# A change to a kernel

A Trainium2 kernel in raw Bass. Each change is traced through the code before it is run; then its result is given, and at the end why.

## The inputs

From the reference program:

~~~python
kernel_name = 'mk_hybrid_d1_jaxref_r8_308b24'
~~~

The reference program's inputs, by name, type and shape:

~~~text
L0_attn_a_x: float32 [4, 1024, 128]
L0_attn_a_w_qkv: float32 [128, 384]
L0_attn_a_w_proj: float32 [128, 128]
L0_attn_b_wq: float32 [128, 128]
L0_attn_b_bq: float32 [128]
L0_attn_b_wk: float32 [128, 128]
L0_attn_b_bk: float32 [128]
L0_attn_b_wv: float32 [128, 128]
L0_attn_b_bv: float32 [128]
L0_attn_b_wo: float32 [128, 128]
L0_attn_b_bo: float32 [128]
L0_attn_b_rot_cos: float32 [512, 4]
L0_attn_b_rot_sin: float32 [512, 4]
L0_ffn_router_w: float32 [8, 128]
L0_ffn_w1_all: float32 [8, 128, 128]
L0_ffn_w2_all: float32 [8, 128, 128]
~~~

## The kernel

This version passes the check below. Parts that the changes do not touch are left out, as marked.

~~~python
from contextlib import ExitStack
import numpy as np
import concourse.bass as bass
from concourse import mybir
F32 = mybir.dt.float32
BF16 = mybir.dt.bfloat16
U32 = mybir.dt.uint32
ALU = mybir.AluOpType
ACT = mybir.ActivationFunctionType
AX = mybir.AxisListType
P = 128
BATCH, T, C = 4, 1024, 128
HEADS = 16
D = C // HEADS
TOKENS = BATCH * T
TILES = TOKENS // P
CHUNK = 512
CT = CHUNK // P
CHUNKS = TOKENS // CHUNK
EXPERTS = 8
EPS = 1e-5
SCALE = float(np.float32(D) ** np.float32(-0.5))
PARTS = 3
MROW = 96
KROWS = MROW + PARTS
QUAD = 4
QUADS = HEADS // QUAD
KB = T // P
HT = T // HEADS
VW = D + 1
NEG = -1.0e30
SCORE_SLOTS = 4
WEIGHT_GROUPS = 2
MAX_SLOTS = 3
def flat(n):
# ... lines 36 to 84 stand in the diff
    FULL_FROM = 0 if rope else 2
    STORES = 16 * 2 * PARTS
    with ExitStack() as ctx:
        def sb(n, shape, dt):
            return ctx.enter_context(nc.sbuf_tensor(f"{name}_{n}", shape, dt))
        def psum(n, shape, dt=F32):
# ... lines 91 to 99 stand in the diff
        rest = sb("rest", [P, 2, 2, CHUNK], F32)
        parts = sb("parts", [P, 2, 2, PARTS * CHUNK], BF16)
# ... lines 102 to 109 stand in the diff
        taken = sem("taken")
        v_ready = sem("v_ready")
        v_stored = sem("v_stored")
        full_ready = sem("full_ready")
        part1 = sem("part1")
        rest1 = sem("rest1")
        part2 = sem("part2")
        part3 = sem("part3")
        rows_set = sem("rows_set")
        stored = [sem(f"stored{p}") for p in range(2)]
        block = ctx.enter_context(nc.Block())
        @block.sync
        def _(sp):
            for p in range(2):
                sp.sem_inc(stored[p], 16)
            def steps(i, k):
                p = k % 2
                sp.wait_ge(part3, i * 4 + (2 * k + 2 + 4))
                for s in range(2):
                    for r in range(PARTS):
                        src = parts[:, p, s, r * CHUNK:(r + 1) * CHUNK]
                        if rope:
                            dst = qk_parts[s][r][:, bass.ds(i * (2 * CHUNK) + k * CHUNK, CHUNK)]
                        else:
                            dst = qk_parts[s][r].rearrange("h p t -> p h t")[
                                :, bass.ds(i * (2 * CHUNK // HT) + k * (CHUNK // HT), CHUNK // HT), :]
                            src = src.rearrange("p (h t) -> p h t", t=HT)
                        sp.dma_start(dst, src).then_inc(stored[p], 16)
            chunks(sp, steps)
            for p in range(2):
# ... lines 140 to 145 stand in the diff
                pool.wait_ge(rows_set, len(q_rows) + len(k_rows) + n)
                pool.memset(buf[MROW:KROWS, :], 1.0).then_inc(rows_set, 1)
# ... lines 148 to 168 stand in the diff
                for s in range(2):
                    act.wait_ge(rest1, i * 4 + (2 * k + s + 1))
                    act.copy(parts[:, k % 2, s, CHUNK:2 * CHUNK], rest[:, k % 2, s, :]).then_inc(part2, 1)
# ... lines 172 to 179 stand in the diff
                             psV[:, p, :].rearrange("p (a d) -> p a d", d=D)).then_inc(v_stored, 1)
                act.wait_ge(stored[p], i * STORES + (k // 2 * STORES + 16))
# ... lines 182 to 190 stand in the diff
            if rope:
                dve.sem_inc(taken, NJ)
# ... lines 193 to 213 stand in the diff
                        half = slice(p * CHUNK, (p + 1) * CHUNK)
                        for w, (to, table) in enumerate(((full, W["cos"]), (turned, W["sin"]))):
                            dve.wait_ge(projected, i * (2 * NJ) + (NJ * k + 2 * s + w + 1))
                            dve.tensor_tensor(to[:, p, s, :], psJ[:, 2 * s + w, :], table[:, half],
                                              ALU.mult).then_inc(taken, 1)
                    else:
                        dve.wait_ge(projected, i * (2 * NJ) + (NJ * k + s + 1))
                        if s == 0:
                            dve.tensor_scalar(full[:, p, s, :], psJ[:, s, :], W["gain"], W["gain_bq"],
                                              ALU.mult, ALU.add).then_inc(full_ready, 1)
# ... lines 224 to 266 stand in the diff
                        mm = pe.matmul(psV[:, p, flat(u)], xT[:, p, flat(u)], W["v"], start=True, stop=True)
                else:
                    wv = W["v"].rearrange("c (kb g d) -> c g kb d", g=2, d=D)
                    for h in range(CHUNK // HT):
                        for g in range(2):
                            mm = pe.matmul(psV[g * HT:(g + 1) * HT, p, h * HT:(h + 1) * HT],
                                           xT[:, p, h * HT:(h + 1) * HT], wv[:, g], start=True, stop=True)
                mm.then_inc(v_ready, 1)
            chunks(pe, steps)
def feed_forward(nc, outer, name, X, W, ident, out_dma):
    with ExitStack() as ctx:
        def sb(n, shape, dt):
            return ctx.enter_context(nc.sbuf_tensor(f"{name}_{n}", shape, dt))
        def psum(n, shape, dt=F32):
            return ctx.enter_context(nc.psum_tensor(f"{name}_{n}", shape, dt))
# ... lines 282 to 291 stand in the diff
        logits = sb("logits", [P, CT, E], F32)
        top = sb("top", [P, CT, 8], F32)
        top_at = sb("top_at", [P, CT, 8], U32)
        at = sb("at", [P, CT, 2], F32)
        gap = sb("gap", [P, CT], F32)
        egap = sb("egap", [P, CT], F32)
        esum = sb("esum", [P, CT], F32)
        prob = sb("prob", [P, CT, 2], F32)
        chosen = sb("chosen", [P, 2, CT, E], F32)
# ... lines 301 to 310 stand in the diff
        gate_step = sem("gate_step")
        GATE_STEPS = 18
        gap_ready = sem("gap_ready")
        egap_ready = sem("egap_ready")
        h_ready = sem("h_ready")
        relued = sem("relued")
        hidden_ready = sem("hidden_ready")
# ... lines 318 to 324 stand in the diff
            def _(sp):
                def steps(i, k):
                    sp.wait_ge(added, i * (2 * E * CT) + ((k + 1) * E * CT + CT * YS))
# ... lines 328 to 338 stand in the diff
            def exp_gap(i, k):
# ... lines 340 to 346 stand in the diff
            exp_gap(0, 0)
            def steps(i, k):
                for e in range(E):
# ... lines 350 to 370 stand in the diff
                base = i * (2 * GATE_STEPS) + GATE_STEPS * k
                dve.wait_ge(routed, i * 2 + (k + 1))
# ... lines 373 to 379 stand in the diff
                dve.tensor_tensor(gap[:, :], top[:, :, 1], top[:, :, 0], ALU.subtract).then_inc(gap_ready, 1)
                for u in range(CT):
                    dve.max_index(top_at[:, u, :], top[:, u, :], logits[:, u, :]).then_inc(gate_step, 1)
                dve.wait_ge(gate_step, base + 9)
                dve.tensor_copy(at[:, :, :], top_at[:, :, 0:2]).then_inc(gate_step, 1)
                dve.wait_ge(gate_step, base + 10)
                for c in range(2):
                    dve.tensor_tensor(chosen[:, c, :, :], W["iota"], wide(at[:, :, c]),
                                      ALU.is_equal).then_inc(gate_step, 1)
            def weigh(i, k):
                base = i * (2 * GATE_STEPS) + GATE_STEPS * k
                dve.wait_ge(egap_ready, i * 2 + (k + 1))
                dve.tensor_scalar(esum[:, :], egap[:, :], 1.0, None, ALU.add).then_inc(gate_step, 1)
                dve.wait_ge(gate_step, base + 13)
                dve.reciprocal(prob[:, :, 0], esum[:, :]).then_inc(gate_step, 1)
                dve.wait_ge(gate_step, base + 14)
                dve.tensor_tensor(prob[:, :, 1], prob[:, :, 0], egap[:, :], ALU.mult).then_inc(gate_step, 1)
                dve.wait_ge(gate_step, base + 15)
                for c in range(2):
                    dve.tensor_tensor(chosen[:, c, :, :], chosen[:, c, :, :], wide(prob[:, :, c]),
                                      ALU.mult).then_inc(gate_step, 1)
                dve.wait_ge(gate_step, base + 17)
# ... lines 402 to 413 stand in the diff
                    dve.wait_ge(added, i * (2 * E * CT) + (n * CT + CT * YS))
                    for u in range(CT):
# ... lines 416 to 433 stand in the diff
                for u in range(CT):
                    mm = pe.matmul(psR[:, u * E:(u + 1) * E], xT[:, k % 2, flat(u)], W["router"],
                                   start=True, stop=True)
                mm.then_inc(routed, 1)
            def outputs(i, n):
                pe.wait_ge(hidden_ready, i * (2 * E) + (n + 1 + 2))
                pe.wait_ge(added, i * (2 * E * CT) + (n * CT + CT))
                for u in range(CT):
                    mm = pe.matmul(psY[:, n % YS, flat(u)], hidden[:, n % HS, flat(u)], W["w2"][:, n % E, :],
                                   start=True, stop=True)
                mm.then_inc(y_ready, 1)
            transpose(0, 0)
            route(0, 0)
            def steps(i, k):
# ... lines 448 to 460 stand in the diff
                outputs(0, n)
USES = ("max", "turn_max", "turn_out", "turn_batch", "project")
def uses(steps):
    return sum(s[0] in USES for s in steps)
def max_units(causal):
    units = []
    for qt in range(KB):
        keys = P * (qt + 1) if causal else T
        for half in range(-(-keys // CHUNK)):
            n = min(CHUNK, keys - CHUNK * half)
            heads = min(QUAD, CHUNK // n) if n != 3 * P else 1
            for j in range(0, QUAD, heads):
                units.append((j, heads, qt, half, n, causal and CHUNK * half + n == keys))
    return units
def quad_steps(causal, previous, project, ahead):
    lead = 0.34 if causal else 0.22
    lag = 6 if causal else 4
    groups = [(h, kb) for h in range(2) for kb in range(4 * (h + 1) if causal else KB)]
    first_half = QUAD * sum(h == 0 for h, _ in groups)
    costs = [CHUNK - (max(0, P * kb - CHUNK * h) if causal else 0) for h, kb in groups]
    units = max_units(causal)
    at = [0.0]
    for u in units:
        at.append(at[-1] + u[1] * u[4] + 40)
    at = [x / at[-1] for x in at]
    steps, done, turn_at = [], 0.0, None
    following = [(1, k, at[k] - lead) for k in range(len(units))] + [(2, k, at[k] + 1 - lead) for k in range(len(units))]
    following = [f for f in following if f[0] <= ahead and 0 <= f[2] < 1]
    for g, (h, kb) in enumerate(groups):
        for j in range(QUAD):
# ... lines 491 to 493 left out
            while following and following[0][2] < done - 1e-9:
                by, k, _ = following.pop(0)
# ... lines 496 to 513 left out
def first_steps(causal):
    steps = [("max", 0, k) for k in range(len(max_units(causal)))]
# ... lines 516 to 518 left out
class Round:
    def __init__(self, plans, base, per_round):
        self.plans, self.base, self.per_round = plans, base, per_round
        self.start = {r: sum(uses(plans[x]) for x in plans if x < r) for r in plans}
# ... lines 523 to 527 left out
        at = self.start[r] + use
# ... lines 529 to 531 left out
def attend(nc, outer, name, causal, X, V, Q, K, qk_parts, w_out, bias_out, ident, ident_bf, mask, x_dram, max_dram):
    with ExitStack() as ctx:
        def sb(n, shape, dt):
            return ctx.enter_context(nc.sbuf_tensor(f"{name}_{n}", shape, dt))
        def psum(n, shape, dt=F32):
            return ctx.enter_context(nc.psum_tensor(f"{name}_{n}", shape, dt))
        def sem(n):
            return outer.enter_context(nc.semaphore(f"{name}_{n}"))
# ... lines 540 to 555 left out
        loaded = [sem(f"loaded{s}") for s in range(QUADS)]
# ... lines 557 to 571 left out
        x_loaded = sem("x_loaded")
        x_biased = sem("x_biased")
        passed = sem("passed")
        units = max_units(causal)
        groups = [s for s in quad_steps(causal, False, False, 0) if s[0] == "weigh"]
# ... lines 577 to 586 left out
        first = Round({0: first_plan}, 0, 0)
# ... lines 588 to 604 left out
        block = ctx.enter_context(nc.Block())
        @block.sync
        def _(sp):
            def load(b, q):
                for i in range(PARTS):
                    for j in range(PARTS):
                        for s, buf in enumerate((Q[q], K[q])):
# ... lines 612 to 620 left out
                            sp.dma_start(dst, src).then_inc(loaded[q], 16)
            load(0, 0)
            load(0, 1)
            if x_dram is not None:
                sp.dma_start(x_dram.rearrange("(t p) c -> p t c", p=P),
                             X[:, :].rearrange("p (t c) -> p t c", c=C)).then_inc(x_stored, 16)
                sp.wait_ge(x_stored, 16)
                for b in range(BATCH):
                    for g in range(2):
                        sp.dma_start(X[g * HT:(g + 1) * HT, b * KB * C:(b + 1) * KB * C]
                                     .rearrange("p (k c) -> p k c", c=C),
                                     x_order(x_dram, b, g)).then_inc(x_loaded, 16)
            def quad(rnd, b, r):
                if rnd.base:
                    sp.wait_ge(a_ready, rnd.ready(b, r, 0))
# ... lines 636 to 638 left out
                for step in rnd.plans[r]:
                    use += step[0] in USES
                    if step[0] == "turn_max":
                        sp.wait_ge(a_free, rnd.ready(b, r, use))
# ... lines 643 to 645 left out
                        sp.wait_ge(rows_stored, b * (16 * QUADS) + 16 * (r + step[1] + 1))
# ... lines 647 to 650 left out
        def _(pool):
# ... lines 652 to 660 left out
            def split_maxima(b, r):
# ... lines 662 to 667 left out
                pool.tensor_tensor(max_rest[:, s, :], neg_max[:, s, :], max_parts[:, s, 0, :],
                                   ALU.subtract).then_inc(max_step, 1)
# ... lines 670 to 673 left out
                pool.tensor_tensor(max_parts[:, s, 2, :], max_rest[:, s, :], max_parts[:, s, 1, :],
                                   ALU.subtract).then_inc(max_step, 1)
            copy_values(0, 0)
            def quad(rnd, b, r):
# ... lines 678 to 694 left out
                if rnd is first and x_dram is not None:
                    pool.wait_ge(x_loaded, 16 * 2 * BATCH)
# ... lines 697 to 702 left out
        def _(act):
            act.sem_inc(exp_done, SCORE_SLOTS)
            act.sem_inc(out_copied, 1)
            def copy_out(rnd, b, r, h, back):
                act.wait_ge(c_done, b * (QUADS * G) + ((r - back) * G + (G if h else G_HALF) + WEIGHT_GROUPS))
                if rnd.base:
                    act.wait_ge(a_ready, rnd.ready(b, r, 0))
                act.copy(out_T[:, h, :], psO[:, :]).then_inc(out_copied, 1)
            def quad(rnd, b, r):
                unit = 0
                if rnd is end and r == QUADS:
                    copy_out(rnd, b, r, 1, 1)
                for step in rnd.plans[r]:
                    if step[0] != "scores":
                        continue
                    _, h, kb, j = step
                    n = CHUNK - behind(h, kb)
                    act.wait_ge(b_ready, b * (QUADS * U) + (r * U + unit + 1))
                    if j == 0:
                        act.wait_ge(c_done, b * (QUADS * G) + (r * G + unit // QUAD + 1))
                    act.activation(weights[:, unit % (QUAD * WEIGHT_GROUPS), 0:n],
                                   psB[:, unit % SCORE_SLOTS, 0:n], ACT.Exp, scale=SCALE
                                   ).then_inc(exp_done, 1)
                    if unit == QUAD * (G_HALF + 1):
                        copy_out(rnd, b, r, 0, 0)
                    if unit == 0 and rnd.base:
                        copy_out(rnd, b, r, 1, 1)
                    unit += 1
            rounds(act, quad)
        @block.vector
        def _(dve):
# ... lines 734 to 736 left out
            def quad(rnd, b, r):
                use = 0
                for step in rnd.plans[r]:
# ... lines 740 to 745 left out
                    if kind == "max":
                        s = (r + step[1]) % 2
                        j, heads, qt, half, n, _ = units[step[2]]
# ... lines 749 to 759 left out
                    elif kind == "turn_out":
                        _, h, back = step
                        q = (r - back) % QUADS
                        y = bank.rearrange("p (t j w) -> p t j w", t=CT, j=QUAD)
                        dve.reciprocal(inverse[:, h, :, :], y[:, :, :, D]).then_inc(inverted, 1)
                        dve.wait_ge(inverted, b * (2 * QUADS) + (2 * (r - back) + h + 1))
                        dve.tensor_tensor(
# ... lines 767 to 769 left out
                            ALU.mult).then_inc(a_free, 1)
                    elif kind == "turn_batch":
                        dve.tensor_copy(out_nT[:, step[1], :], bank).then_inc(a_free, 1)
                    elif kind == "project":
# ... lines 774 to 776 left out
                        dve.tensor_tensor(x, x, bank, ALU.add).then_inc(a_free, 1)
            rounds(dve, quad)
        @block.tensor
        def _(pe):
            pe.sem_inc(c_done, WEIGHT_GROUPS)
            pe.wait_ge(set_up, 2)
            def quad(rnd, b, r):
                use = unit = group = diag = 0
                turned = {}
                for step in rnd.plans[r]:
# ... lines 787 to 792 left out
                    if kind == "max":
                        _, by, k = step
                        q = (r + by) % QUADS
                        if k == 0:
                            pe.wait_ge(loaded[q], b * (16 * NLOAD) + 16 * NLOAD * ((r + by) // QUADS + 1))
                        j, heads, qt, half, n, diagonal = units[k]
                        for jj in range(heads):
                            to = bank[:, jj * n:(jj + 1) * n]
# ... lines 801 to 810 left out
                    elif kind == "turn_out":
                        _, h, back = step
# ... lines 813 to 824 left out
                    elif kind == "project":
                        pe.wait_ge(a_free, rnd.ready(b, r, turned[step[1]]))
# ... lines 827 to 830 left out
                    elif kind == "scores":
                        _, h, kb, j = step
# ... lines 833 to 841 left out
                    elif kind == "weigh":
                        _, h, kb = step
# ... lines 844 to 863 left out
def layer(nc, x, w_qkv, w_proj, wq_t, bq, wk_t, bk, wv_t, bv, wo_t, bo, rot_cos, rot_sin, router_t, w1, w2,
          rope_cos, rope_sin, identity, causal_mask, iota, out):
    qk_a = [nc.dram_tensor(f"{n}_parts_a", (PARTS, C, TOKENS), BF16, kind="Internal").ap() for n in "qk"]
# ... lines 867 to 869 left out
    with ExitStack() as ctx:
        def sb(n, shape, dt=F32):
            return ctx.enter_context(nc.sbuf_tensor(n, shape, dt))
        def sem(n):
            return ctx.enter_context(nc.semaphore(n))
        X = sb("X", [P, TILES * C])
        V = sb("V", [P, TILES * HEADS, VW])
        ident = sb("ident", [P, P])
        ident_bf = sb("ident_bf", [P, P], BF16)
        mask = sb("mask", [P, P])
        mask_bf = sb("mask_bf", [P, P], BF16)
        wqkv = sb("wqkv", [P, 3 * C])
        turned = sb("turned_w", [P, 2, HEADS, D])
        wproj = sb("wproj", [P, C])
        wb = sb("wb", [P, 4, C])
        bv_sb = sb("bv_sb", [P, CHUNK])
        bo_sb = sb("bo_sb", [P, C])
        cols = sb("cols", [P, 4])
        squares = sb("squares", [P, 2])
        gains = sb("gains", [P, 2])
        router = sb("router", [P, EXPERTS])
        w1_sb = sb("w1_sb", [P, EXPERTS, C])
        w2_sb = sb("w2_sb", [P, EXPERTS, C])
        iota_sb = sb("iota_sb", [P, CT * EXPERTS])
        Q = [sb(f"Q{s}", [P, QUAD * T], BF16) for s in range(QUADS)]
# ... lines 895 to 937 stand in the diff
        project(nc, ctx, "pb", X, {
            "q": wb[:, 0, :], "k": wb[:, 1, :], "v": wb[:, 2, :], "gain": gains[:, 0:1],
            "gain_bq": gains[:, 1:2], "bk": cols[:, 1:2], "bv": bv_sb[:, :],
        }, V, qk_b, ident[:, :])
        attend(nc, ctx, "ab", False, X, V, Q, K, qk_b, wb[:, 3, :], bo_sb[:, :], ident[:, :], ident_bf[:, :],
               mask_bf[:, :], x_dram, max_dram)
        def store(sp, i, k, signal):
            p = k % 2
            for g in range(2):
                rows = out.rearrange("b (t k g) c -> g t b k c", t=HT, k=KB)[g][
                    :, bass.ds(i + k // 2, 1), CT * p:CT * p + CT, :]
                sp.dma_start(rows, X[g * HT:(g + 1) * HT, bass.ds(i * T + k * CHUNK, CHUNK)]
                             .rearrange("p (o k c) -> p o k c", o=1, c=C)).then_inc(signal, 16)
        feed_forward(nc, ctx, "fb", X, experts, ident[:, :], store)
def kernel(**inputs):
# ... lines 953 to 965 left out
    bv = a("L0_attn_b_bv").reshape(HEADS // 2, 2, 1, D)
    arrays = {
# ... lines 968 to 988 left out
        "iota": np.tile(np.arange(EXPERTS, dtype=np.float32), (P, CT)),
# ... lines 990 to 998 left out
~~~

## The check

Each version is built for the chip and then run in the instruction-level simulator with its race detector on. The run must end, and the outputs must be finite and agree with the reference within bounds. A version can fail by a data race, a semaphore race, a deadlock, NaN or inf, wrong values, a read of memory that it has not written, or a refusal by the build. The simulator fills memory that was never written with NaN and refuses most reads of bytes that still belong to an earlier tile. The race detector takes semaphore waits and drains, with what follows from them, as order. Queue order serves between TensorE's matmuls and transposes, except in the row-tile case below; on another engine it does not order a compute instruction's write after an earlier compute instruction's read, whatever the distance. It also counts as data races, when nothing orders them, two engines on one PSUM bank and 32-partition quadrant, reads included; two matmuls from different row tiles of one tiling mode into one bank and quadrant; and two Pool instructions in which different Q7 cores both read or both write the same 16 partitions, the cores being counted from each operand's start partition. A wait on an engine's compute instruction covers its earlier compute instructions. Most reads of SBUF or PSUM bytes last written under another tensor's name are refused, padding included.

## Change 1, to the kernel above

~~~diff
--- before.py
+++ after.py
@@ -36,49 +36,63 @@
     return slice(n * C, (n + 1) * C)
 def apart(engine, passed):
     engine.sem_inc(passed, 1)
-def layer_norm_stats(nc, sb, sem, X, mv, rstd):
-    stats = sb("stats", [P, TILES, 6], F32)
-    std = sb("std", [P, TILES], F32)
-    stats_done = sem("stats_done")
-    aggr_done = sem("aggr_done")
-    var_ready = sem("var_ready")
-    std_ready = sem("std_ready")
-    rstd_ready = sem("rstd_ready")
-    def vector_part(dve):
-        with dve.Fori(0, TILES // 4) as i:
-            for u in range(4):
-                dve.bn_stats(stats[:, bass.ds(i * 4 + u, 1), :],
-                             X[:, bass.ds(i * (4 * C) + u * C, C)]).then_inc(stats_done, 1)
-        dve.wait_ge(stats_done, TILES)
-        for t in range(TILES):
-            dve.bn_aggr(mv[:, t, :], stats[:, t, :]).then_inc(aggr_done, 1)
-        dve.wait_ge(aggr_done, TILES)
-        dve.tensor_scalar(std[:, :], mv[:, :, 1], EPS, None, ALU.add).then_inc(var_ready, 1)
-        dve.wait_ge(std_ready, 1)
-        dve.reciprocal(rstd[:, :], std[:, :]).then_inc(rstd_ready, 1)
-        dve.wait_ge(rstd_ready, 1)
-    def scalar_part(act):
-        act.wait_ge(var_ready, 1)
-        act.activation(std[:, :], std[:, :], ACT.Sqrt).then_inc(std_ready, 1)
-    return vector_part, scalar_part
-def chunks(engine, steps):
+def chunks(engine, steps, ahead=1):
+    pairs = (CHUNKS - 1 - ahead) // 2
     steps(0, 0)
-    with engine.Fori(0, CHUNKS // 2 - 1) as i:
+    with engine.Fori(0, pairs) as i:
         for k in (1, 2):
             steps(i, k)
-    steps(CHUNKS // 2 - 1, 1)
-def is_first(i, k):
-    return k == 0
-def is_last(i, k):
-    return k == 1 and isinstance(i, int)
+    for k in range(2 * pairs + 1, CHUNKS):
+        steps(0, k)
+def follows(i, k, ahead=1):
+    return not isinstance(i, int) or 2 * i + k + ahead < CHUNKS
 def tile(X, i, k, u):
     return X[:, bass.ds(i * (2 * CHUNK) + (k * CHUNK + u * C), C)]
-def normalise_chunk(dve, xn, X, mv, rstd, i, k, normed):
-    for u in range(CT):
-        t = i * (2 * CT) + (k * CT + u)
-        dve.tensor_scalar(xn[:, k % 2, flat(u)], tile(X, i, k, u), mv[:, bass.ds(t, 1), 0], rstd[:, bass.ds(t, 1)],
-                          ALU.subtract, ALU.mult).then_inc(normed, 1)
-def project(nc, outer, name, X, W, V, qk_parts, ident, q_rows=(), k_rows=()):
+class LayerNorm:
+    def __init__(self, nc, sb, sem, X):
+        self.X = X
+        self.stats = sb("stats", [P, 2, CT, 6], F32)
+        self.mv = sb("mv", [P, 2, CT, 2], F32)
+        self.std = sb("std", [P, 2, CT], F32)
+        self.rstd = sb("rstd", [P, 2, CT], F32)
+        self.xn = sb("xn", [P, 2, CHUNK], F32)
+        self.measured = sem("measured")
+        self.merged = sem("merged")
+        self.var_ready = sem("var_ready")
+        self.std_ready = sem("std_ready")
+        self.rstd_ready = sem("rstd_ready")
+        self.normed = sem("normed")
+    def measure(self, dve, i, k):
+        p = k % 2
+        if k >= 2:
+            dve.wait_ge(self.normed, i * 4 + 2 * (k - 1))
+        for u in range(CT):
+            dve.bn_stats(self.stats[:, p, u, :], tile(self.X, i, k, u)).then_inc(self.measured, 1)
+        dve.wait_ge(self.measured, i * (2 * CT) + CT * (k + 1))
+        apart(dve, self.passed)
+        for u in range(CT):
+            dve.bn_aggr(self.mv[:, p, u, :], self.stats[:, p, u, :]).then_inc(self.merged, 1)
+        dve.wait_ge(self.merged, i * (2 * CT) + CT * (k + 1))
+        dve.tensor_scalar(self.std[:, p, :], self.mv[:, p, :, 1], EPS, None, ALU.add).then_inc(self.var_ready, 1)
+    def root(self, act, i, k):
+        act.wait_ge(self.var_ready, i * 2 + (k + 1))
+        act.activation(self.std[:, k % 2, :], self.std[:, k % 2, :], ACT.Sqrt).then_inc(self.std_ready, 1)
+    def invert(self, dve, i, k):
+        dve.wait_ge(self.std_ready, i * 2 + (k + 1))
+        dve.reciprocal(self.rstd[:, k % 2, :], self.std[:, k % 2, :]).then_inc(self.rstd_ready, 1)
+    def normalise(self, pool, i, k, transposed):
+        p = k % 2
+        pool.wait_ge(self.rstd_ready, i * 2 + (k + 1))
+        if k >= 2:
+            pool.wait_ge(transposed, i * 2 + (k - 1))
+        xn = self.xn[:, p, :].rearrange("p (u c) -> p u c", c=C)
+        x = self.X[:, bass.ds(i * (2 * CHUNK) + k * CHUNK, CHUNK)].rearrange("p (u c) -> p u c", c=C)
+        pool.tensor_tensor(xn, x, self.mv[:, p, :, 0].unsqueeze(2).broadcast_to([P, CT, C]),
+                           ALU.subtract).then_inc(self.normed, 1)
+        pool.wait_ge(self.normed, i * 4 + (2 * k + 1))
+        pool.tensor_tensor(xn, xn, self.rstd[:, p, :].unsqueeze(2).broadcast_to([P, CT, C]),
+                           ALU.mult).then_inc(self.normed, 1)
+def project(nc, outer, name, X, W, V, qk_parts, ident, q_rows=(), k_rows=(), arrivals={}, aside=None):
     rope = "q_turned" in W
     sides = ["q", "q_turned", "k", "k_turned"] if rope else ["q", "k"]
     NJ = len(sides)
@@ -91,9 +105,8 @@
             return ctx.enter_context(nc.psum_tensor(f"{name}_{n}", shape, dt))
         def sem(n):
             return outer.enter_context(nc.semaphore(f"{name}_{n}"))
-        mv = sb("mv", [P, TILES, 2], F32)
-        rstd = sb("rstd", [P, TILES], F32)
-        xn = sb("xn", [P, 2, CHUNK], F32)
+        norm = LayerNorm(nc, sb, sem, X)
+        norm.passed = sem("passed")
         xT = sb("xT", [P, 2, CHUNK], F32)
         full = sb("full", [P, 2, 2, CHUNK], F32)
         turned = sb("turned", [P, 2, 2, CHUNK], F32)
@@ -102,8 +115,6 @@
         psT = psum("psT", [P, CHUNK])
         psJ = psum("psJ", [P, NJ, CHUNK])
         psV = psum("psV", [P, 2, CHUNK])
-        stats_vector, stats_scalar = layer_norm_stats(nc, sb, sem, X, mv, rstd)
-        normed = sem("normed")
         transposed = sem("transposed")
         xT_ready = sem("xT_ready")
         projected = sem("projected")
@@ -140,6 +151,9 @@
                 sp.wait_ge(stored[p], STORES * (CHUNKS // 2) + 16)
         @block.gpsimd
         def _(pool):
+            norm.normalise(pool, 0, 0, transposed)
+            if q_rows:
+                pool.wait_ge(norm.normed, 2)
             for buf in q_rows + k_rows:
                 pool.memset(buf[P // 2:P, :].bitcast(U32), 0).then_inc(rows_set, 1)
             for n, buf in enumerate(k_rows):
@@ -148,21 +162,33 @@
             if k_rows:
                 pool.wait_ge(rows_set, len(q_rows) + 2 * len(k_rows))
             pool.sem_inc(part3, 4)
-            def steps(i, k):
-                p = k % 2
+            def third_parts(i, k):
                 for s in range(2):
                     pool.wait_ge(rest1, i * 4 + (2 * k + s + 1))
                     pool.wait_ge(part2, i * 4 + (2 * k + s + 1))
-                    pool.tensor_tensor(parts[:, p, s, 2 * CHUNK:3 * CHUNK], rest[:, p, s, :],
-                                       parts[:, p, s, CHUNK:2 * CHUNK], ALU.subtract).then_inc(part3, 1)
+                    pool.tensor_tensor(parts[:, k % 2, s, 2 * CHUNK:3 * CHUNK], rest[:, k % 2, s, :],
+                                       parts[:, k % 2, s, CHUNK:2 * CHUNK], ALU.subtract).then_inc(part3, 1)
+            def steps(i, k):
+                p = k % 2
+                if follows(i, k):
+                    norm.normalise(pool, i, k + 1, transposed)
+                if rope:
+                    for s in range(2):
+                        pool.wait_ge(taken, i * (2 * NJ) + (NJ * k + 2 * s + 2 + NJ))
+                        pool.tensor_tensor(full[:, p, s, :], full[:, p, s, :], turned[:, p, s, :],
+                                           ALU.add).then_inc(full_ready, 1)
+                if k > 0:
+                    third_parts(i, k - 1)
             chunks(pool, steps)
+            third_parts(0, CHUNKS - 1)
         @block.scalar
         def _(act):
             if rope:
                 act.sem_inc(v_stored, 2)
-            stats_scalar(act)
+            norm.root(act, 0, 0)
+            norm.root(act, 0, 1)
             def copy_xT(i, k):
-                act.wait_ge(transposed, i * 2 + (k + 1 + 2))
+                act.wait_ge(transposed, i * 2 + (k + 1))
                 act.wait_ge(v_ready, i * 2 + (k + 1))
                 act.copy(xT[:, k % 2, :], psT[:, :]).then_inc(xT_ready, 1)
             def second_parts(i, k):
@@ -172,8 +198,12 @@
             copy_xT(0, 0)
             def steps(i, k):
                 p = k % 2
-                if not is_last(i, k):
+                if follows(i, k):
                     copy_xT(i, k + 1)
+                if follows(i, k, 2):
+                    norm.root(act, i, k + 2)
+                if k > 0:
+                    second_parts(i, k - 1)
                 if rope:
                     act.wait_ge(v_ready, i * 2 + (k + 1 + 2))
                     act.copy(V[:, bass.ds(i * 128 + k * 64, 64), 0:D],
@@ -182,9 +212,7 @@
                 for s in range(2):
                     act.wait_ge(full_ready, i * 4 + (2 * k + s + 1 + FULL_FROM))
                     act.copy(parts[:, p, s, 0:CHUNK], full[:, p, s, :]).then_inc(part1, 1)
-                if not is_first(i, k):
-                    second_parts(i, k - 1)
-            chunks(act, steps)
+            chunks(act, steps, 2)
             second_parts(0, CHUNKS - 1)
         @block.vector
         def _(dve):
@@ -193,21 +221,26 @@
             else:
                 dve.sem_inc(full_ready, FULL_FROM)
                 dve.sem_inc(v_stored, 2)
-            stats_vector(dve)
-            def norm(i, k):
-                dve.wait_ge(transposed, i * 2 + (k + 1))
-                normalise_chunk(dve, xn, X, mv, rstd, i, k, normed)
+            def measure(i, k):
+                if isinstance(i, int) and k in arrivals:
+                    dve.wait_ge(*arrivals[k])
+                norm.measure(dve, i, k)
             def rests(i, k):
                 p = k % 2
                 for s in range(2):
                     dve.wait_ge(part1, i * 4 + (2 * k + s + 1))
                     dve.tensor_tensor(rest[:, p, s, :], full[:, p, s, :], parts[:, p, s, 0:CHUNK],
                                       ALU.subtract).then_inc(rest1, 1)
-            norm(0, 0)
+            measure(0, 0)
+            norm.invert(dve, 0, 0)
+            measure(0, 1)
+            norm.invert(dve, 0, 1)
             def steps(i, k):
                 p = k % 2
-                if not is_last(i, k):
-                    norm(i, k + 1)
+                if follows(i, k, 2):
+                    measure(i, k + 2)
+                if k > 0:
+                    rests(i, k - 1)
                 for s in range(2):
                     dve.wait_ge(part3, i * 4 + (2 * k + s + 1))
                     if rope:
@@ -224,43 +257,39 @@
                         else:
                             dve.tensor_scalar(full[:, p, s, :], psJ[:, s, :], W["bk"], None,
                                               ALU.add).then_inc(full_ready, 1)
-                if rope:
-                    for s in range(2):
-                        dve.wait_ge(taken, i * (2 * NJ) + (NJ * k + 2 * s + 2 + NJ))
-                        dve.tensor_tensor(full[:, p, s, :], full[:, p, s, :], turned[:, p, s, :],
-                                          ALU.add).then_inc(full_ready, 1)
-                if not is_first(i, k):
-                    rests(i, k - 1)
+                if follows(i, k, 2):
+                    norm.invert(dve, i, k + 2)
                 if not rope:
                     dve.wait_ge(v_ready, i * 2 + (k + 1 + 2))
                     dve.tensor_tensor(V[:, bass.ds(i * 128 + k * 64, 64), 0:D],
                                       psV[:, p, :].rearrange("p (a d) -> p a d", d=D),
                                       W["bv"].rearrange("p (a d) -> p a d", d=D), ALU.add).then_inc(v_stored, 1)
-            chunks(dve, steps)
+            chunks(dve, steps, 2)
             rests(0, CHUNKS - 1)
+            if aside is not None:
+                aside(dve)
         @block.tensor
         def _(pe):
-            pe.sem_inc(transposed, 2)
             pe.sem_inc(v_ready, 2)
             def transpose(i, k):
-                pe.wait_ge(normed, i * (2 * CT) + (CT * k + CT))
+                pe.wait_ge(norm.normed, i * 4 + (2 * k + 2))
                 if k:
                     pe.wait_ge(xT_ready, i * 2 + k)
                 for u in range(CT):
-                    last = pe.transpose(psT[:, flat(u)], xn[:, k % 2, flat(u)], ident)
+                    last = pe.transpose(psT[:, flat(u)], norm.xn[:, k % 2, flat(u)], ident)
                 last.then_inc(transposed, 1)
             transpose(0, 0)
             def steps(i, k):
                 p = k % 2
                 pe.wait_ge(xT_ready, i * 2 + (k + 1))
-                if not is_last(i, k):
-                    transpose(i, k + 1)
                 for w, side in enumerate(sides):
                     if rope:
                         pe.wait_ge(taken, i * (2 * NJ) + (NJ * k + w + 1))
                     else:
                         pe.wait_ge(full_ready, i * 4 + (2 * k + w + 1))
                     pe.matmul(psJ[:, w, :], W[side], xT[:, p, :], start=True, stop=True).then_inc(projected, 1)
+                    if w == NJ // 2 - 1 and follows(i, k):
+                        transpose(i, k + 1)
                 pe.wait_ge(v_stored, i * 2 + (k + 1))
                 if rope:
                     for u in range(CT):
@@ -282,10 +311,11 @@
         def sem(n):
             return outer.enter_context(nc.semaphore(f"{name}_{n}"))
         E = EXPERTS
-        HS, YS, LAG = 4, 2, 2
-        mv = sb("mv", [P, TILES, 2], F32)
-        rstd = sb("rstd", [P, TILES], F32)
-        xn = sb("xn", [P, 2, CHUNK], F32)
+        XT_AT, ROUTE_AT, TOP_AT = 5, 6, 5
+        LAG = 2
+        PH, HS, YS = 2, 4, 4
+        norm = LayerNorm(nc, sb, sem, X)
+        norm.passed = sem("passed")
         xT = sb("xT", [P, 2, CHUNK], F32)
         relu = sb("relu", [P, 2, CHUNK], F32)
         hidden = sb("hidden", [P, HS, CHUNK], F32)
@@ -301,10 +331,8 @@
         weight = sb("weight", [P, 2, CT, E], F32)
         psT = psum("psT", [P, CHUNK])
         psR = psum("psR", [P, CHUNK])
-        psH = psum("psH", [P, HS, CHUNK])
+        psH = psum("psH", [P, PH, CHUNK])
         psY = psum("psY", [P, YS, CHUNK])
-        stats_vector, stats_scalar = layer_norm_stats(nc, sb, sem, X, mv, rstd)
-        normed = sem("normed")
         transposed = sem("transposed")
         xT_ready = sem("xT_ready")
         routed = sem("routed")
@@ -318,7 +346,6 @@
         y_ready = sem("y_ready")
         added = sem("added")
         out_stored = sem("out_stored")
-        passed = sem("passed")
         block = ctx.enter_context(nc.Block())
         if out_dma is not None:
             @block.sync
@@ -328,11 +355,18 @@
                     out_dma(sp, i, k, out_stored)
                 chunks(sp, steps)
                 sp.wait_ge(out_stored, 32 * CHUNKS)
+        @block.gpsimd
+        def _(pool):
+            norm.normalise(pool, 0, 0, transposed)
+            def steps(i, k):
+                if follows(i, k):
+                    norm.normalise(pool, i, k + 1, transposed)
+            chunks(pool, steps)
         @block.scalar
         def _(act):
-            act.sem_inc(relued, HS)
+            act.sem_inc(relued, PH)
             act.sem_inc(hidden_ready, 2)
-            stats_scalar(act)
+            norm.root(act, 0, 0)
             def copy_xT(i, k):
                 act.wait_ge(transposed, i * 2 + (k + 1))
                 act.copy(xT[:, k % 2, :], psT[:, :]).then_inc(xT_ready, 1)
@@ -340,7 +374,7 @@
                 act.wait_ge(gap_ready, i * 2 + (k + 1))
                 act.activation(egap[:, :], gap[:, :], ACT.Exp).then_inc(egap_ready, 1)
             def square(i, n):
-                act.wait_ge(relued, i * (2 * E) + (n + 1 + HS))
+                act.wait_ge(relued, i * (2 * E) + (n + 1 + PH))
                 act.wait_ge(y_ready, i * (2 * E) + (n + 1))
                 act.activation(hidden[:, n % HS, :], relu[:, n % 2, :], ACT.Square).then_inc(hidden_ready, 1)
             copy_xT(0, 0)
@@ -350,21 +384,20 @@
                     n = E * k + e
                     act.wait_ge(h_ready, i * (2 * E) + (n + 1))
                     act.wait_ge(hidden_ready, i * (2 * E) + (n + 1))
-                    act.activation(relu[:, n % 2, :], psH[:, n % HS, :], ACT.Relu).then_inc(relued, 1)
+                    act.activation(relu[:, n % 2, :], psH[:, n % PH, :], ACT.Relu).then_inc(relued, 1)
                     if n > 0:
                         square(i, n - 1)
-                    if e == 2 and not is_last(i, k):
+                    if e == 0 and follows(i, k):
+                        norm.root(act, i, k + 1)
+                    if e == XT_AT and follows(i, k):
                         copy_xT(i, k + 1)
-                    if e == 7 and not is_last(i, k):
+                    if e == E - 1 and follows(i, k):
                         exp_gap(i, k + 1)
             chunks(act, steps)
             square(0, E * CHUNKS - 1)
         @block.vector
         def _(dve):
             dve.sem_inc(added, CT * YS)
-            stats_vector(dve)
-            def norm(i, k):
-                normalise_chunk(dve, xn, X, mv, rstd, i, k, normed)
             def wide(x):
                 return x.unsqueeze(2).broadcast_to([P, CT, E])
             def find_top(i, k):
@@ -373,7 +406,7 @@
                 dve.tensor_copy(logits[:, :, :], psR[:, 0:CT * E].rearrange("p (u e) -> p u e", e=E)
                                 ).then_inc(gate_step, 1)
                 dve.wait_ge(gate_step, base + 1)
-                apart(dve, passed)
+                apart(dve, norm.passed)
                 for u in range(CT):
                     dve.max(top[:, u, :], logits[:, u, :]).then_inc(gate_step, 1)
                 dve.wait_ge(gate_step, base + 5)
@@ -402,12 +435,13 @@
                 dve.tensor_tensor(weight[:, k % 2, :, :], chosen[:, 0, :, :], chosen[:, 1, :, :],
                                   ALU.add).then_inc(gate_step, 1)
                 dve.wait_ge(gate_step, base + 18)
-            norm(0, 0)
+            norm.measure(dve, 0, 0)
+            norm.invert(dve, 0, 0)
             find_top(0, 0)
             weigh(0, 0)
             def steps(i, k):
-                if not is_last(i, k):
-                    norm(i, k + 1)
+                if follows(i, k):
+                    norm.measure(dve, i, k + 1)
                 for e in range(E):
                     n = E * k + e
                     dve.wait_ge(y_ready, i * (2 * E) + (n + 1 + HS))
@@ -416,18 +450,20 @@
                         x = tile(X, i, k, u)
                         dve.scalar_tensor_tensor(x, psY[:, e % YS, flat(u)], weight[:, k % 2, u, e:e + 1], x,
                                                  ALU.mult, ALU.add).then_inc(added, 1)
-                    if e == 3 and not is_last(i, k):
+                    if e == 0 and follows(i, k):
+                        norm.invert(dve, i, k + 1)
+                    if e == TOP_AT and follows(i, k):
                         find_top(i, k + 1)
-                if not is_last(i, k):
+                if follows(i, k):
                     weigh(i, k + 1)
             chunks(dve, steps)
         @block.tensor
         def _(pe):
             pe.sem_inc(y_ready, HS)
             def transpose(i, k):
-                pe.wait_ge(normed, i * (2 * CT) + (CT * k + CT))
+                pe.wait_ge(norm.normed, i * 4 + (2 * k + 2))
                 for u in range(CT):
-                    last = pe.transpose(psT[:, flat(u)], xn[:, k % 2, flat(u)], ident)
+                    last = pe.transpose(psT[:, flat(u)], norm.xn[:, k % 2, flat(u)], ident)
                 last.then_inc(transposed, 1)
             def route(i, k):
                 pe.wait_ge(xT_ready, i * 2 + (k + 1))
@@ -448,13 +484,13 @@
                 for e in range(E):
                     n = E * k + e
                     pe.wait_ge(relued, i * (2 * E) + (n + 1))
-                    pe.matmul(psH[:, n % HS, :], W["w1"][:, e, :], xT[:, k % 2, :], start=True, stop=True
+                    pe.matmul(psH[:, n % PH, :], W["w1"][:, e, :], xT[:, k % 2, :], start=True, stop=True
                               ).then_inc(h_ready, 1)
                     if n >= LAG:
                         outputs(i, n - LAG)
-                    if e == 1 and not is_last(i, k):
+                    if e == XT_AT and follows(i, k):
                         transpose(i, k + 1)
-                    if e == 4 and not is_last(i, k):
+                    if e == ROUTE_AT and follows(i, k):
                         route(i, k + 1)
             chunks(pe, steps)
             for n in range(E * CHUNKS - LAG, E * CHUNKS):
@@ -895,43 +931,56 @@
         K = [sb(f"K{s}", [P, QUAD * T], BF16) for s in range(QUADS)]
         cos = sb("cos", [P, T])
         sin = sb("sin", [P, T])
-        in_loaded = sem("in_loaded")
         prepared = sem("prepared")
-        LOADS = [(X[:, :].rearrange("p (t c) -> p t c", c=C), x.rearrange("b (t p) c -> p (b t) c", p=P)),
-                 (ident[:, :], identity), (mask[:, :], causal_mask), (wqkv[:, :], w_qkv), (wproj[:, :], w_proj),
-                 (wb[:, 0, :], wq_t), (wb[:, 1, :], wk_t), (wb[:, 2, :], wv_t), (wb[:, 3, :], wo_t),
-                 (bv_sb[:, :], bv), (bo_sb[:, :], bo), (cols[:, 0:1], bq), (cols[:, 1:2], bk),
-                 (cols[:, 2:3], rot_cos), (cols[:, 3:4], rot_sin), (router[:, :], router_t),
-                 (w1_sb[:, :, :], w1.rearrange("e c d -> c e d")), (w2_sb[:, :, :], w2.rearrange("e d c -> d e c")),
-                 (iota_sb[:, :], iota), (cos[:, :], rope_cos), (sin[:, :], rope_sin)]
+        x_tiles = x.rearrange("b (t p) c -> p (b t) c", p=P)
+        def load_x(first, last):
+            return (X[:, first * CHUNK:last * CHUNK].rearrange("p (t c) -> p t c", c=C),
+                    x_tiles[:, first * CT:last * CT, :])
+        def half(to, of, h):
+            return to[:, h * CHUNK:(h + 1) * CHUNK], of[:, h * CHUNK:(h + 1) * CHUNK]
+        groups = [("first_loaded", [load_x(0, 1), (ident[:, :], identity), (wqkv[:, :], w_qkv),
+                                    half(cos, rope_cos, 0), half(sin, rope_sin, 0)]),
+                  ("second_loaded", [load_x(1, 2), half(cos, rope_cos, 1), half(sin, rope_sin, 1)]),
+                  ("x_loaded", [load_x(2, CHUNKS)]),
+                  ("rest_loaded", [
+                      (mask[:, :], causal_mask), (cols[:, 0:1], bq), (cols[:, 1:2], bk), (cols[:, 2:3], rot_cos),
+                      (cols[:, 3:4], rot_sin), (wproj[:, :], w_proj), (router[:, :], router_t),
+                      (w1_sb[:, :, :], w1.rearrange("e c d -> c e d")), (w2_sb[:, :, :], w2.rearrange("e d c -> d e c")),
+                      (iota_sb[:, :], iota), (wb[:, 0, :], wq_t), (wb[:, 1, :], wk_t), (wb[:, 2, :], wv_t),
+                      (wb[:, 3, :], wo_t), (bv_sb[:, :], bv), (bo_sb[:, :], bo)])]
+        loaded = [(sem(n), loads) for n, loads in groups]
+        arrived = [(signal, 16 * len(loads)) for signal, loads in loaded]
         with nc.Block() as block:
             @block.sync
             def _(sp):
-                for to, of in LOADS:
-                    sp.dma_start(to, of).then_inc(in_loaded, 16)
+                for signal, loads in loaded:
+                    for to, of in loads:
+                        sp.dma_start(to, of).then_inc(signal, 16)
             @block.vector
             def _(dve):
                 dve.memset(V[:, :, D:VW], 1.0).then_inc(prepared, 1)
-                dve.wait_ge(in_loaded, 16 * len(LOADS))
-                dve.tensor_copy(ident_bf[:, :], ident[:, :]).then_inc(prepared, 1)
-                dve.tensor_copy(mask_bf[:, :], mask[:, :]).then_inc(prepared, 1)
+                dve.wait_ge(*arrived[0])
                 for s in range(2):
                     w = wqkv[:, s * C:(s + 1) * C].rearrange("c (h d) -> c h d", d=D)
                     dve.tensor_scalar(turned[:, s, :, 0:D // 2], w[:, :, D // 2:D], -1.0, None, ALU.mult
                                       ).then_inc(prepared, 1)
                     dve.tensor_copy(turned[:, s, :, D // 2:D], w[:, :, 0:D // 2]).then_inc(prepared, 1)
-                dve.tensor_tensor(squares[:, :], cols[:, 2:4], cols[:, 2:4], ALU.mult).then_inc(prepared, 1)
-                dve.wait_ge(prepared, 8)
-                dve.tensor_tensor(gains[:, 0:1], squares[:, 0:1], squares[:, 1:2], ALU.add).then_inc(prepared, 1)
-                dve.wait_ge(prepared, 9)
-                dve.tensor_tensor(gains[:, 1:2], gains[:, 0:1], cols[:, 0:1], ALU.mult).then_inc(prepared, 1)
+        def prepare_rest(dve):
+            dve.wait_ge(*arrived[3])
+            dve.tensor_copy(ident_bf[:, :], ident[:, :]).then_inc(prepared, 1)
+            dve.tensor_copy(mask_bf[:, :], mask[:, :]).then_inc(prepared, 1)
+            dve.tensor_tensor(squares[:, :], cols[:, 2:4], cols[:, 2:4], ALU.mult).then_inc(prepared, 1)
+            dve.wait_ge(prepared, 8)
+            dve.tensor_tensor(gains[:, 0:1], squares[:, 0:1], squares[:, 1:2], ALU.add).then_inc(prepared, 1)
+            dve.wait_ge(prepared, 9)
+            dve.tensor_tensor(gains[:, 1:2], gains[:, 0:1], cols[:, 0:1], ALU.mult).then_inc(prepared, 1)
         experts = {"router": router[:, :], "w1": w1_sb, "w2": w2_sb,
                    "iota": iota_sb[:, :].rearrange("p (u e) -> p u e", e=EXPERTS)}
         project(nc, ctx, "pa", X, {
             "q": wqkv[:, 0:C], "k": wqkv[:, C:2 * C], "v": wqkv[:, 2 * C:3 * C],
             "q_turned": turned[:, 0].rearrange("c h d -> c (h d)"),
             "k_turned": turned[:, 1].rearrange("c h d -> c (h d)"), "cos": cos, "sin": sin,
-        }, V, qk_a, ident[:, :], Q, K)
+        }, V, qk_a, ident[:, :], Q, K, {1: arrived[1], 2: arrived[2]}, prepare_rest)
         attend(nc, ctx, "aa", True, X, V, Q, K, qk_a, wproj[:, :], None, ident[:, :], ident_bf[:, :], mask_bf[:, :],
                None, max_dram)
         feed_forward(nc, ctx, "fa", X, experts, ident[:, :], None)
~~~

### Trace

1. Hunks in order.
   - `layer_norm_stats` and `normalise_chunk` go. Class `LayerNorm` comes, with two-slot `stats`, `mv`, `std`, `rstd`, `xn` and seven semaphores. `chunks` and `follows` take `ahead`.
   - `project`: Pool normalises and, with rope, adds `full + turned`. `third_parts`, `second_parts` and `rests` run one chunk late. The initial increment of `transposed` goes. The transpose moves between the projections. `arrivals` and `aside` are new.
   - `feed_forward`: `PH, HS, YS = 2, 4, 4`, a new Pool block, moved `root`, `copy_xT`, `find_top`, `route`.
   - `layer`: four load semaphores in place of `in_loaded`, split `cos`/`sin` loads, `prepare_rest`.

2. Does `chunks` visit all eight chunks? `ahead=1`: `pairs = 3`, trips give chunks 1 to 6, then `steps(0, 7)`. `ahead=2`: `pairs = 2`, chunks 1 to 4, then 5, 6, 7. With a register `i`, `follows` is true; the largest look-ahead is 6+1=7 or 4+2=6. For ints, k=5 with ahead 2 gives chunk 7, and k=6 gives none. The old tail was (3, 1) and is now (0, 7): p is 1 in both, `k // 2` is 3 in both the `store` index and the `stored` wait, and the counts are linear in 2i+k. All eight are covered once.

3. `LayerNorm` reuse, chunk m = 2i+k. `measure` waits `normed >= i*4 + 2*(k-1)` = 2(m-1), so both Pool operations of m-2 are done. That protects `mv` and `rstd`. `std` was read by the reciprocal before `rstd_ready`, which Pool waited on. `stats` slots were read by `bn_aggr`, and DVE waited on `merged`. For m=2 the wait is 2; for m=7 it is 12. `measure` with k=1 is only called with i=0, so the `k >= 2` guard drops no wait inside a loop.

4. `xn`: Pool waits `transposed >= m-1`, which is chunk m-2 read, with no initial increment now. `copy_xT` matches with `i * 2 + (k + 1)`. The in-place multiply waits for `normed` 2m+1, its own subtract. PE waits 2m+2. The operands are SBUF float32 on Pool, so the Trainium skill's ban on Pool touching PSUM is not met. The skill does not speak of zero-step operands on Pool; the form is the one `wide` builds.

5. Do Pool cores clash? The memsets start at partition 64 and at `MROW` = 96, the normalisation at 0. Before the memsets stands `pool.wait_ge(norm.normed, 2)`; after them `rows_set` is awaited in full before the next Pool operation. Both sides of the shift are fenced. In "pb" there are no rows.

6. Loads. Can X be read early? Chunk 0 follows `dve.wait_ge(*arrived[0])` in the first block. `measure(0, 1)` waits `arrived[1]`, `measure(0, 2)` from `steps(0, 0)` waits `arrived[2]`, which covers chunks 2 to 7. Pool reads X behind `rstd_ready`, hence behind those waits. The second halves of `cos` and `sin` are used at chunk 1, after `arrived[1]`. `mask`, `cols`, `wb`, `w1` and the rest are awaited in `prepare_rest`, inside pa's block and ahead of every later block. Each threshold is 16 times its own list's length, so no partial count can pass.

7. `prepared`: memset 1, `turned` 4, then two copies and squares make 8; gains reach 9 and 10. The wait for 8 has left the first block. Are the `turned` weights then ordered before PE reads them? The block's end stands between. X written by fa's DVE adds is likewise read by pb's DVE across a block end, and the block end carries order between engine instructions in both places. The DMAs, which it might not cover, have explicit waits.

8. Project hazards after the move. `full` and `turned` in slot p are rewritten after `part3` shows third part of k-2; that follows the Pool add, ACT's `part1` copy and `rest1`. `rests(k-1)` overwrites `rest` of k-3, and DVE waited for `part3` of k-3 in step k-1. Pool's add waits `taken` NJ + 4k + 2s + 2: both products. ACT's late second part writes a slot whose `stored` wait it made in step k-1. `psT` is rewritten after `xT_ready` of chunk k; `xT` after V of k-2 through `v_ready`.

9. Project progress, a middle step k=3. PE's first half needs `taken` of 2, transposes 4 after Pool normalises 4, which needs `invert` of 4 from DVE step 2. That needs root(4), in ACT step 2 after `copy_xT(3)`, which needs PE's transpose in step 2; its input was inverted in DVE step 1. Pool reaches step 3 after third(1), needing rest1(1) from DVE step 2 early and part2(1) from ACT step 2. ACT's part2(1) follows root(4), whose variance DVE measured first in step 2. DVE's `part3` for step 3 needs third(1). Every edge points backward. In the prologue roots 0 and 1 precede `copy_xT(0)`; DVE measures both without needing it.

10. Feed-forward counts. PSUM: 1+1+2+4 = 8 banks, as before with 1+1+4+2. PE waits `relued >= n+1` with 2 initial: relu n-2 done, matching `n % PH`. Square waits `n+1+PH`. Outputs wait `added >= 4n+4` with 16 initial: add n-4 done, matching `YS`. `hidden` stays at four with `y_ready` initial 4. `e % YS` equals `n % YS` since 8 divides by 4.

11. Feed-forward `psR`: route(k+1) at e=6 follows outputs(8k+4), whose `added` wait covers add 8k, later in DVE order than `find_top(k)`'s copy. `psT`: transpose(k+1) comes after route(k) waited on its `xT_ready`. X: Pool reads chunk m before the transpose that leads to any add into it.

12. Feed-forward progress. ACT at e=0 does relu(8k), square(8k-1), then root(k+1). The square comes first, so DVE can finish add 8k-1 and measure. `invert` follows add 8k, from outputs(8k) at PE e=2; the transpose at e=5 needs only adds to 8k-1 plus the normalisation. ACT copies at e=5 after square 4; route at e=6. `find_top` after add 5 needs outputs(5) at PE e=7 and square 5 at ACT e=6. `exp_gap` at e=7 waits for that alone, and square 6 precedes it. `weigh` follows add 7, whose square comes after `exp_gap`. No loop forms.

13. Space and names: the statistics buffers shrink, and semaphores grow by about five. `is_first` and `is_last` are gone from every printed use; the unprinted attend lines are not guessed at.

14. Nothing found fails. The riskiest new access is PE's read of `turned`, closed by the block boundary; next is Pool's read of X, closed by `dve.wait_ge(*arrivals[k])` through `rstd_ready`. The forecast is a pass.

Verdict before the run: it passes the check (chance of passing: 87 in 100).

### Result

The version passed the check.

## Why change 1 passed

A near version failed with a data race:

~~~text
RaceCondition: Serialization hazard (Pool instruction with Q7 core 4 writing SBUF partitions 64-79 then Pool instruction with Q7 core 0 writing SBUF partitions 64-79): the earlier instruction is Pool instruction #7 and engine Pool is only synchronized with Pool instructions through #6 when the current instruction issues; two Q7 cores both reading, or both writing, the same 16 SBUF partitions at the same time can corrupt data and hang the Pool engine (seen on trn2 hardware). Make the Pool engine wait for the earlier instruction's completion before it issues the current one.
Earlier instruction:
[cut]
~~~

From that version to this one:

~~~diff
--- before.py
+++ after.py
@@ -153,4 +153,6 @@
         def _(pool):
             norm.normalise(pool, 0, 0, transposed)
+            if q_rows:
+                pool.wait_ge(norm.normed, 2)
             for buf in q_rows + k_rows:
                 pool.memset(buf[P // 2:P, :].bitcast(U32), 0).then_inc(rows_set, 1)
~~~

Pool now runs `norm.normalise(pool, 0, 0, transposed)` ahead of the row memsets. Its tensors start at partition 0, so Q7 core 4 writes partitions 64-79. `pool.memset(buf[P // 2:P, :].bitcast(U32), 0)` starts at 64, so core 0 writes 64-79.

The deciding rule is in the check and the message: in two Pool instructions, two different cores may not both write the same 16 partitions unless a wait on the earlier instruction's completion, or a drain, orders them. The Trainium skill's page on the GPSIMD engine agrees that consecutive Pool instructions are no barrier between the cores.

The version keeps order with `pool.wait_ge(norm.normed, 2)`: the subtract raises `normed` to 1, the multiply to 2. The near version differs only by lacking that `if q_rows:` wait. Its message has Pool synchronized through #6, with #7 written by core 4 and then partitions 64-79 by core 0. The earlier text is cut, so #7 is likely the multiply, the subtract being covered by the wait inside `normalise`, and the later one the first memset.

Behind the memsets, `pool.wait_ge(rows_set, len(q_rows) + 2 * len(k_rows))` fences the return to partition 0. The `MROW` memsets have their own `rows_set` wait. In "pb" no rows are passed, so nothing needs fencing. The hazard is real on trn2; a chip run of either version is not run.

The trace in hindsight. Step 5 decided it: it names the starts 64, 96 and 0 and quotes the wait that the near version lacks.

One wording and one count are false. Step 14 calls "PE's read of `turned`" the "riskiest new access". That read stood in the earlier kernel too, across the same block end; what changed is that `dve.wait_ge(prepared, 8)` left that block. The Pool order of step 5 was the riskier spot, and step 14 omits it.

Step 1 gives class `LayerNorm` seven semaphores: its `__init__` makes six, and the seventh, `norm.passed`, is set by `project` and `feed_forward`. The other counts recount as stated, the five added semaphores among them. The pass settles, for the simulator, step 4's doubt on zero-step Pool operands. Step 13 sets the left-out attend lines aside.

To carry over. When a change puts a Pool instruction next to one whose operands start at another partition, map the Q7 cores from each start and look for a wait on the earlier instruction's last increment, on both sides of the shift.
